# A change to a kernel

A Trainium2 kernel in raw Bass. Each change is traced through the code before it is run; then its result is given, and at the end why.

## The inputs

From the reference program:

~~~python
kernel_name = 'mk_gnn_preln_d4_gnn_r64_623f81'
~~~

The reference program's inputs, by name, type and shape:

~~~text
x: float32 [100000, 64]
src: int32 [25000]
dst: int32 [25000]
edge_attr_32: float32 [25000, 32]
edge_weight: float32 [25000]
edge_weight1: float32 [25000, 1]
L0_gnn_W3: float32 [128, 64]
L0_gnn_b3: float32 [128]
L0_gnn_W4: float32 [64, 128]
L0_gnn_b4: float32 [64]
L1_gnn_t: float32 [1]
L2_gnn_u: float32 [16, 1]
L2_gnn_W1: float32 [97, 128]
L2_gnn_b1: float32 [128]
L2_gnn_W2: float32 [128, 64]
L2_gnn_b2: float32 [64]
L3_gnn_W: float32 [64, 128]
L3_gnn_b: float32 [64]
~~~

## The kernel

This version passes the check below. Parts that the changes do not touch are left out, as marked.

~~~python
import concourse.bass as bass
from concourse import mybir
from contextlib import ExitStack
N, C, E = 100000, 64, 25000
HID = 128
ATTR = 32
P = 125
T = E // P
U = 4
CE = U * P
CHUNKS = T // U
PAIRS = CHUNKS // 2
ND = N // P
HALF = ND // 2
GC = 2 * U
# ... lines 16 to 22 stand in the diff
TW = C + 1
LISTS = 5
LIST_U = {k: 4 if k < 3 else 2 if k < 5 else 1 for k in range(2, LISTS + 2)}
U2 = max(LIST_U.values())
NR = P * 209
# ... lines 28 to 39 left out
    for _ in range(N_SUB):
# ... lines 41 to 46 left out
class Chain:
    def __init__(self, eng, sem, base=0):
        self.eng, self.sem, self.base, self.n = eng, sem, base, 0
    def put(self, ins):
        self.n += 1
        ins.then_inc(self.sem, 1)
        return self.n
    def need(self, n):
        self.eng.wait_ge(self.sem, self.base + n)
    def link(self, ins):
        self.need(self.put(ins))
def gnn(nc, x, src_pad, dst_pad, attr, w, w3t, b3, w4t, b4, t_in, u_in, w1, b1, w2, b2, wl3, bl3, ratios, out):
    f32, i32, u8, f16 = mybir.dt.float32, mybir.dt.int32, mybir.dt.uint8, mybir.dt.float16
    ALU, ACT, AX = mybir.AluOpType, mybir.ActivationFunctionType, mybir.AxisListType
# ... lines 61 to 68 stand in the diff
    same_dst, same_src = (nc.dram_tensor(n, [E], u8).ap() for n in ("same_dst", "same_src"))
    srcs_pad = nc.dram_tensor("sorted_src", [E + 2], f32).ap()
    terms = [nc.dram_tensor(f"terms{i}", [NR, TW], f32).ap() for i in range(4)]
    series = nc.dram_tensor("series_by_place", [NR, C], f32).ap()
    lists = {k: nc.dram_tensor(f"list{k}", [NR, 4], f32).ap() for k in range(2, LISTS + 2)}
    tile_rows = lambda a: a.rearrange("(r e) -> r e", e=2 * P)
    tile_major = lambda a: a.rearrange("(t p) -> p t", p=P)
    chunk_rows = lambda a, c: a[bass.ds(c * CE, CE), :].rearrange("(u p) f -> p u f", p=P)
    ctx = ExitStack()
    with ctx:
        ctx.enter_context(nc.allow_non_contiguous_dma("index columns and broadcasts"))
        def alloc(stack):
            used = []
            def sem(name):
                used.append(nc.alloc_semaphore(name))
                return used[-1]
# ... lines 85 to 91 left out
        sb = lambda name, shape, dt=f32: ctx.enter_context(nc.sbuf_tensor(name, shape, dt))
        two = [ctx.enter_context(nc.psum_tensor(f"banks{i}", [128, 2, 512], f32)) for i in range(4)]
        bank = [two[i // 2][:, i % 2, :] for i in range(8)]
        pool_went_on, pe_went_on = (ctx.enter_context(nc.semaphore(n)) for n in ("pool_went_on", "pe_went_on"))
        filled = ctx.enter_context(nc.semaphore("filled"))
        ident = sb("ident", [128, 128])
# ... lines 98 to 104 stand in the diff
        srcS_end, x3_i, place2_i = (sb(n, [P, T], i32) for n in ("srcS_end", "x3_i", "place2_i"))
        XQ = sb("xq", [P, T, C])
        mask_d = sb("mask_d", [C, E], u8)
        head = sb("head", [P, T, HEAD])
# ... lines 109 to 115 left out
        zero_rows = sb("zero_rows", [P, U * C])
# ... lines 117 to 126 left out
        one = sb("one", [P, 1])
# ... lines 128 to 132 left out
        def brd(a, n, f=C):
            return a.unsqueeze(2).to_broadcast([P, n, f])
        def rows(a, n):
            return a.unsqueeze(1).to_broadcast([P, n, a.shape[-1]])
        def exists(n, m, k):
            return not isinstance(m, int) or 0 <= 2 * m + k < n
        def pipeline(eng, turn, n, ahead, behind, first=None):
            lo, hi = (behind + 1) // 2, (n - ahead) // 2
            for g in range(-ahead if first is None else first, 2 * lo):
                turn(0, g)
            with eng.Fori(0, hi - lo) as j:
                turn(j + lo, 0)
                turn(j + lo, 1)
            for k in range(n + behind - 2 * hi):
                turn(hi, k)
# ... lines 148 to 182 left out
        r3 = lambda a, n=U: a[:, :].rearrange("p (u f) -> p u f", u=n)
        def prows(ps, f=C):
            return ps[0:P, 0:U * f].rearrange("p (u f) -> p u f", f=f)
        with ExitStack() as st:
            sb, sem, sems = alloc(st)
# ... lines 188 to 190 left out
            key = [sb("srcF", [P, T]), sb("dstF", [P, T])]
            hi, lo = [sb(f"hi{k}", [P, T]) for k in range(2)], [sb(f"lo{k}", [P, T]) for k in range(2)]
            q_i, tmp, tmp2 = sb("q_i", [P, T], i32), sb("tmp", [P, T]), sb("tmp2", [P, T])
# ... lines 194 to 199 left out
            words = sb("words", [P, ND, NW])
# ... lines 201 to 206 stand in the diff
            src_ready, x_got, empty_ready, hi_T, hi_r = (sem(n) for n in ("src_ready", "x_gathered", "empty_ready", "hi_T", "hi_ready"))
            hist = [bank[0], bank[1], bank[2], bank[3]]
            loaded, built, stored = sem("loaded"), sem("built"), sem("stored")
# ... lines 210 to 217 left out
            with nc.Block() as block:
# ... lines 219 to 249 left out
                def _(pool):
                    pool.memset(ident[:, :], 0.0).then_inc(built, 1)
                    pool.memset(tri[:, :], 1.0).then_inc(built, 1)
                    pool.memset(sentinel[:, :], -1.0).then_inc(built, 1)
                    pool.memset(earlier[:, :], 1.0).then_inc(built, 1)
                    pool.iota(iota_i[:, :], pattern=[[1, ND]], base=0, channel_multiplier=0).then_inc(built, 1)
# ... lines 256 to 262 stand in the diff
                                       pattern=[[1, P]], channel_multiplier=-1).then_inc(built, 1)
                    pool.affine_select(out=tri_lt[:, :], in_=tri_lt[:, :], compare_op=ALU.is_gt, fill=0.0, base=0,
                                       pattern=[[-1, P]], channel_multiplier=1).then_inc(built, 1)
# ... lines 266 to 272 stand in the diff
                        pool.indirect_dma_start(out=XQ[:, t, :], out_offset=None, in_=x,
                                                in_offset=bass.IndirectOffsetOnAxis(ap=src_i[:, t:t + 1], axis=0)).then_inc(x_got, 16)
                    pool.wait_ge(x_got, 16 * T)
# ... lines 276 to 282 stand in the diff
                        for part in PARTS:
                            act.dma_start(table.rearrange("(p c) f -> p (c f)", p=P).rearrange("p (k z) -> p k z", z=width)[part, :, :],
                                          zeros[part, 0:width].unsqueeze(1).to_broadcast([part.stop - part.start, n // width, width])).then_inc(filled, 16)
# ... lines 286 to 301 stand in the diff
                            ins = pe.transpose(bank[5 + k // 2][0:P, (k % 2 * 2 + i) * (T // 2):(k % 2 * 2 + i + 1) * (T // 2)],
# ... lines 303 to 306 left out
                    with pe.Fori(0, T // 2 - 1) as j:
# ... lines 308 to 333 left out
                def _(dve):
# ... lines 335 to 341 left out
                    dve.memset(zero_rows[:, :], 0.0)
                    dve.memset(ones[:, :], 1.0)
# ... lines 344 to 350 stand in the diff
                    dve.tensor_tensor(out=same[:, :], in0=dst_row[:, :], in1=dst_row0[:, :], op=ALU.is_equal).then_inc(same_ready, 1)
# ... lines 352 to 367 left out
                    for k, key_i in enumerate((src_i, dst_i)):
# ... lines 369 to 377 left out
                        link(dve.tensor_tensor(out=hi[k][:, :], in0=hi[k][:, :], in1=tmp[:, :], op=ALU.subtract))
                        link(dve.scalar_tensor_tensor(out=lo[k][:, :], in0=hi[k][:, :], scalar=-float(ND), in1=key[k][:, :],
                                                      op0=ALU.mult, op1=ALU.add))
                        link(dve.tensor_scalar(tmp[:, :], lo[k][:, :], float(ND), None, ALU.is_ge))
                        link(dve.tensor_tensor(out=hi[k][:, :], in0=hi[k][:, :], in1=tmp[:, :], op=ALU.add))
                        link(dve.scalar_tensor_tensor(out=lo[k][:, :], in0=hi[k][:, :], scalar=-float(ND), in1=key[k][:, :],
# ... lines 384 to 395 stand in the diff
                    with dve.Fori(0, T // 2) as j:
                        for b in range(2):
                            t = j * 2 + b
                            dve.wait_ge(hot_used[b], j)
                            for k in range(2):
                                dve.tensor_scalar(hi_hot[k][b][:, :], iota_hi[:, :], hi[k][:, bass.ds(t, 1)], None, ALU.is_equal)
# ... lines 402 to 449 left out
                self.centred, self.squared, self.var_r, self.std_r = (sems(nm + x) for x in ("centred", "squared", "var", "std"))
# ... lines 451 to 565 left out
        def gather_some(pool, rows_sb, f, table, ix, sem_, limit):
            for u in range(U):
                pool.indirect_dma_start(out=rows_sb[:, u * f:(u + 1) * f], out_offset=None, in_=table,
                                        in_offset=bass.IndirectOffsetOnAxis(ap=ix[:, u:u + 1], axis=0),
                                        bounds_check=limit - 1, oob_is_err=False).then_inc(sem_, 16)
        def scatter(pool, table, ix, rows_sb, f, sem_, limit=N):
# ... lines 572 to 676 left out
        with ExitStack() as st:
# ... lines 678 to 696 left out
            with nc.Block() as block:
# ... lines 698 to 855 left out
                def _(pe):
# ... lines 857 to 890 left out
                    pipeline(pe, turn, CHUNKS, 0, 1)
        with ExitStack() as st:
            sb, sem, sems = alloc(st)
            G, XD, Y, XC, SQ, H = ([sb(f"c2_{n}{b}", [P, U * C]) for b in range(2)] for n in ("g", "xd", "y", "xc", "sq", "h"))
            rec = [sb(f"rec{b}", [P, U * PAYW]) for b in range(2)]
# ... lines 896 to 902 stand in the diff
            nodes = Nodes((sb, sem, sems), 0, CHUNKS)
            with nc.Block() as block:
# ... lines 905 to 926 left out
                def _(sp):
# ... lines 928 to 946 left out
                    def turn(m, k):
                        load_q(m, k + 2)
                        load_rec(m, k + 1)
                        load_xd(m, k + 1)
                        nodes.load_x(sp, m, k + 2)
                        if exists(CHUNKS, m, k - 1):
# ... lines 953 to 963 stand in the diff
# ... lines 964 to 968 left out
                    def turn(m, k):
# ... lines 970 to 972 left out
                        cols = bass.ds(c * U, U)
# ... lines 974 to 994 left out
                        if now:
# ... lines 996 to 998 left out
                            if exists(CHUNKS, m, k - 2):
# ... lines 1000 to 1006 stand in the diff
                def _(act):
                    def gather_index(m, k):
                        if exists(CHUNKS, m, k):
                            b = k % 2
                            if exists(CHUNKS, m, k - 2):
                                act.wait_ge(got[b], (m + k // 2) * (16 * U))
                            act.activation(ixj[b][:, :], head[:, bass.ds((2 * m + k) * U, U), JD], ACT.Copy).then_inc(ix_r, 1)
                    def record(m, k):
                        if exists(CHUNKS, m, k):
                            b = k % 2
                            cols = bass.ds((2 * m + k) * U, U)
# ... lines 1018 to 1047 left out
                    def turn(m, k):
                        c, b = 2 * m + k, k % 2
                        if exists(CHUNKS, m, k):
                            pe.wait_ge(s_r, c + 1)
                            if exists(CHUNKS, m, k - 1):
                                pe.wait_ge(y_r, c)
                            back(pe, bank[1], S[b], C, s_back)
                        nodes.turn_h(pe, m, k)
                        forward(m, k + 1)
                        nodes.first_layer(pe, m, k)
                        nodes.second_layer(pe, m, k)
                    pipeline(pe, turn, CHUNKS, 1, 0)
        mask_s = ctx.enter_context(nc.sbuf_tensor("mask_s", [TW, E], u8))
        with ExitStack() as st:
# ... lines 1062 to 1064 left out
            recs = sb("recs", [P, T, RCNT])
# ... lines 1066 to 1071 left out
            with nc.Block() as block:
# ... lines 1073 to 1086 left out
                def _(dve):
                    dve.wait_ge(recs_in, 16)
# ... lines 1089 to 1094 stand in the diff
                    ch.link(dve.tensor_tensor(out=tmp[:, :], in0=tmp[:, :], in1=head[:, :, OWN], op=ALU.mult))
                    ch.link(dve.tensor_tensor(out=x3_i[:, :], in0=tmp[:, :], in1=head[:, :, JD], op=ALU.add))
                    dve.wait_ge(row_mm, 1)
                    dve.tensor_copy(cur[:, :], bank[2][0:T // 2, 0:2 * P]).then_inc(row_r, 1)
                    dve.wait_ge(rows_in, 32)
# ... lines 1100 to 1135 left out
        with ExitStack() as st:
            sb, sem, sems = alloc(st)
            G = [sb(f"t1_g{b}", [P, U * C]) for b in range(2)]
            M, TR = ([sb(f"t1_{n}{b}", [P, U * TW]) for b in range(2)] for n in ("m", "tr"))
# ... lines 1140 to 1145 left out
            got, lr_sent, stored, x1_in, base_stored = (sems(f"t1_{n}") for n in ("gathered", "list_sent", "stored", "x1_in", "base_stored"))
# ... lines 1147 to 1150 left out
            with nc.Block() as block:
                @block.gpsimd
                def _(pool):
                    def turn(m, k):
                        c, b, q = 2 * m + k, k % 2, m + k // 2
                        if exists(CHUNKS, m, k):
                            pool.wait_ge(ix_r, c + 1)
                            if exists(CHUNKS, m, k - 2):
                                pool.wait_ge(m_r, c - 1)
                            pool.sem_inc(pool_went_on, 1)
                            gather(pool, G[b], C, h1, ixs[b], got[b])
                            pool.wait_ge(lr_r, c + 1)
                            pool.sem_inc(pool_went_on, 1)
                            scatter(pool, lists[2], ixl_t[b], lrec[b], 4, lr_sent[b], E + 1)
                    pipeline(pool, turn, CHUNKS, 0, 1)
                    for b in range(2):
                        pool.wait_ge(lr_sent[b], 16 * U * PAIRS)
# ... lines 1168 to 1247 left out
                def _(act):
                    def indices(m, k):
                        if exists(CHUNKS, m, k):
                            b, q = k % 2, m + k // 2
                            cols = bass.ds((2 * m + k) * U, U)
                            if exists(CHUNKS, m, k - 2):
                                act.wait_ge(got[b], q * (16 * U))
                            act.activation(ixs[b][:, :], dend_i[:, cols], ACT.Copy).then_inc(ix_r, 1)
                            if exists(CHUNKS, m, k - 2):
                                act.wait_ge(lr_sent[b], q * (16 * U))
# ... lines 1258 to 1264 stand in the diff
                        nodes.stds(act, m, k)
                        indices(m, k + 2)
                        if now:
                            act.wait_ge(s_back, c + 1)
                            if exists(CHUNKS, m, k - 2):
                                act.wait_ge(stored[b], q * 32)
# ... lines 1271 to 1290 left out
                    def turn(m, k):
                        c, b = 2 * m + k, k % 2
                        if exists(CHUNKS, m, k):
                            pe.wait_ge(s_r, c + 1)
                            if exists(CHUNKS, m, k - 1):
                                pe.wait_ge(row_r, c)
                            back(pe, bank[1], S[b], TW, s_back)
                        nodes.turn_h(pe, m, k)
                        nodes.first_layer(pe, m, k)
                        forward(m, k + 1)
                        nodes.second_layer(pe, m, k)
                    pipeline(pe, turn, CHUNKS, 1, 0)
        for k in range(2, LISTS + 1):
            UL, CL = LIST_U[k], LIST_U[k] * P
            with ExitStack() as s2:
# ... lines 1306 to 1311 left out
                G, M, TR = tl("g", [P, UL * TW]), tl("m", [P, UL * TW]), tl("tr", [P, UL * TW])
# ... lines 1313 to 1315 left out
                base = sb(nm + "base", [P, 1])
# ... lines 1317 to 1326 left out
                    def _(sp):
                        def load(c, b, used):
                            sp.wait_ge(ix_r[b], used)
                            sp.wait_ge(rec_used[b], used)
                            for buf, shift, w_ in ((R, 1, 4), (prv_own, 0, 1), (nxt_own, 2, 1)):
                                sp.dma_start(buf[b][:, :, :], lin[bass.ds(c * CL + shift, CL), 0:w_]
                                             .rearrange("(u p) f -> p u f", p=P)).then_inc(rows_in[b], 16)
                        load(0, 0, 0)
                        with sp.Fori(0, pairs_of(sp)) as j:
                            load(j * 2 + 1, 1, j)
                            load(j * 2 + 2, 0, j + 1)
                    @block.gpsimd
                    def _(pool):
                        def gathers(b, n):
                            pool.wait_ge(ix_r[b], n + 1)
                            pool.wait_ge(m_r[b], n)
                            pool.sem_inc(pool_went_on, 1)
                            for u in range(UL):
                                pool.indirect_dma_start(out=G[b][:, u * TW:(u + 1) * TW], out_offset=None, in_=tin,
                                                        in_offset=bass.IndirectOffsetOnAxis(ap=gix[b][:, u:u + 1], axis=0))\
                                    .then_inc(got[b], 16)
# ... lines 1348 to 1426 left out
                    def _(act):
                        with act.Fori(0, pairs_of(act)) as j:
                            for b in range(2):
                                act.wait_ge(mT[b], j + 1)
                                act.activation(MKT[b][:, :], bank[4 * b + 1][0:TW, 0:CL], ACT.Copy).then_inc(mk_r[b], 1)
# ... lines 1432 to 1455 left out
        with nc.If(left > P), ExitStack() as st:
# ... lines 1457 to 1459 left out
            for first, STEPS in ((2, TERMS // 2), (2 + TERMS // 2, TERMS // 2 - 1)):
                with ExitStack() as s2:
                    sb, sem, sems = alloc(s2)
                    G, TR = ([sb(f"tk{first}_{n}{b}", [P, U * TW]) for b in range(2)] for n in ("g", "tr"))
                    M = [sb(f"tk{first}_m{b}", [P, U * C]) for b in range(2)]
# ... lines 1465 to 1576 left out
                    def _(sp):
                        sp.dma_start(edge_rows(series), DEL[:, :, :]).then_inc(series_out, 16)
                        sp.dma_start(terms[3][0:E, :].rearrange("(p c) f -> p (c f)", p=P).rearrange("p (k z) -> p k z", z=2 * P),
                                     zero_rows[:, 0:2 * P].unsqueeze(1).to_broadcast([P, T * TW // (2 * P), 2 * P])).then_inc(series_out, 16)
                        sp.wait_ge(series_out, 32)
        with nc.Else():
            with ExitStack() as s2:
# ... lines 1584 to 1587 left out
                G, X, ACC, DL = sb("tl_g", [P, TW]), sb("tl_x", [P, C]), sb("tl_acc", [P, C]), sb("tl_dl", [P, C])
# ... lines 1589 to 1594 left out
                    def _(sp):
                        sp.dma_start(R[:, :], last[1:1 + P, :]).then_inc(rows_in, 16)
                        sp.dma_start(nxt_own[:, :], last[2:2 + P, 0:1]).then_inc(rows_in, 16)
                    @block.gpsimd
                    def _(pool):
                        pool.wait_ge(ix_r, 1)
                        pool.indirect_dma_start(out=G[:, :], out_offset=None, in_=terms[2 * ((LISTS + 1) % 2)],
                                                in_offset=bass.IndirectOffsetOnAxis(ap=gix[:, 0:1], axis=0)).then_inc(got, 16)
                        pool.wait_ge(dl_r, 1)
                        pool.indirect_dma_start(out=series, out_offset=bass.IndirectOffsetOnAxis(ap=tix[:, 0:1], axis=0),
                                                in_=DL[:, :], in_offset=None, compute_op=ALU.add).then_inc(added, 16)
                        pool.wait_ge(added, 16)
                    @block.tensor
                    def _(pe):
                        pe.wait_ge(rows_in, 32)
                        pe.transpose(bank[0][0:P, 0:P], R[:, 1:2].to_broadcast([P, P]), ident[0:P, 0:P])
                        pe.transpose(bank[1][0:P, 0:P], R[:, 0:1].to_broadcast([P, P]), ident[0:P, 0:P]).then_inc(keys_T, 1)
                        with pe.Fori(0, TERMS - LISTS - 1) as i:
                            pe.wait_ge(x_r, i + 1)
                            pe.matmul(bank[2][0:P, 0:C], MT[:, :], X[:, :], start=True, stop=True).then_inc(g_mm, 1)
                        pe.wait_ge(x_r, TERMS - LISTS + 1)
                        pe.matmul(bank[3][0:P, 0:C], SEG[:, :], ACC[:, :], start=True, stop=True).then_inc(sums_mm, 1)
# ... lines 1617 to 1644 left out
        with ExitStack() as s2:
            sb, sem, sems = alloc(s2)
            B0, H, O, D, D2 = ([sb(f"l2_{n}{b}", [P, U * C]) for b in range(2)] for n in ("base", "delta", "o", "series", "second"))
# ... lines 1648 to 1655 left out
            ixe_r, a_in, a_T, sum_r, sc_r, mean_r, z_mm, z_r, l2_mm, o_r, sent, kept = (sems(f"l2_{n}") for n in (
                "ixe_ready", "attr_in", "attr_T", "sums", "scanned", "mean", "z_mm", "z", "rows_mm", "rows", "sent", "kept"))
            d_in, d_used, delta_r = sems("l2_series_in"), sems("l2_series_used"), sems("l2_delta")
            dl, rl, m1 = sem("l2_sums_link"), sem("l2_rows_link"), sem("l2_zero")
            with nc.Block() as block:
                @block.gpsimd
                def _(pool):
                    with pool.Fori(0, PAIRS) as j:
                        for b in range(2):
                            pool.wait_ge(o_r[b], j + 1)
                            pool.wait_ge(ixe_r[b], j + 1)
                            pool.sem_inc(pool_went_on, 1)
                            scatter(pool, out, ixe[b], O[b], C, sent[b])
                    for b in range(2):
                        pool.wait_ge(sent[b], 16 * U * PAIRS)
                @block.sync
                def _(sp):
                    def turn(m, k):
# ... lines 1674 to 1683 stand in the diff
                            sp.dma_start(r3(D2[b]), chunk_rows(terms[3], c)[:, :, 0:C]).then_inc(d_in[b], 16)
                        if exists(CHUNKS, m, k - 2):
                            c, b, q = 2 * m + k - 2, k % 2, m + (k - 2) // 2
                            sp.wait_ge(delta_r[b], q + 1)
                            sp.dma_start(chunk_rows(delta_src, c), r3(H[b])).then_inc(kept[b], 16)
# ... lines 1689 to 1694 left out
                def _(dve):
# ... lines 1696 to 1701 left out
                    def turn(m, k):
# ... lines 1703 to 1720 left out
                        if exists(CHUNKS, m, k - 1):
# ... lines 1722 to 1731 left out
                            if exists(CHUNKS, m, k - 3):
                                dve.wait_ge(sent[b], q * (16 * U))
                            dve.tensor_tensor(out=O[b][:, :], in0=H[b][:, :], in1=B0[b][:, :], op=ALU.add).then_inc(o_r[b], 1)
                            assert ch.n == KR
# ... lines 1736 to 1742 stand in the diff
                            act.wait_ge(l2_mm[b], q)
                        act.activation(Z[b][:, :], bank[4 * b + 1][0:HID, 0:CE], ACT.Relu, bias=b1u[:, :]).then_inc(z_r[b], 1)
# ... lines 1745 to 1751 stand in the diff
                        if exists(CHUNKS, m, k + 1):
                            b, q = (k + 1) % 2, m + (k + 1) // 2
                            pe.wait_ge(a_in[b], q * 32 + 32)
# ... lines 1755 to 1757 left out
                            for u in range(U):
                                at = slice(u * P, (u + 1) * P)
# ... lines 1760 to 1762 left out
                        if exists(CHUNKS, m, k):
# ... lines 1764 to 1767 left out
                            if exists(CHUNKS, m, k - 2):
                                pe.wait_ge(o_r[b], q)
                            for u in range(U):
                                ins = pe.matmul(bank[4 * b + 2][0:P, u * C:(u + 1) * C], Z[b][:, u * P:(u + 1) * P], w2_sb[:, :], start=True, stop=True)
                            ins.then_inc(l2_mm[b], 1)
# ... lines 1773 to 1814 stand in the diff
            s_, v_, sd_, rs_ = ([sb(f"l3_{n}{b}", [P, 2 * U]) for b in range(2)] for n in ("sum", "var", "std", "rstd"))
# ... lines 1816 to 1822 stand in the diff
            rU = lambda a: r3(a, 2 * U)
            with nc.Block() as block:
                @block.gpsimd
                def _(pool):
                    def turn(m, k):
# ... lines 1828 to 1834 left out
                        if exists(CHUNKS, m, k - 3):
                            b, q = (k - 3) % 2, m + (k - 3) // 2
                            pool.wait_ge(o_r[b], q + 1)
                            pool.wait_ge(ixe_r[b], q + 1)
                            pool.sem_inc(pool_went_on, 1)
                            scatter(pool, out, ixe[b], O[b], C, sent[b])
# ... lines 1841 to 1846 stand in the diff
                        ins = dve.memset(MX[b][:, :], 0.0)
# ... lines 1848 to 1850 left out
                    def turn(m, k):
                        now, ahead = exists(CHUNKS, m, k), exists(CHUNKS, m, k + 1)
                        b, q = k % 2, m + k // 2
                        a, qa = (k + 1) % 2, m + (k + 1) // 2
# ... lines 1855 to 1861 stand in the diff
                            ch.need(summed)
                            dve.scalar_tensor_tensor(out=rU(XC[a]), in0=brd(s_[a][:, :], 2 * U), scalar=-1.0 / C, in1=rU(G[a]),
                                                     op0=ALU.mult, op1=ALU.add).then_inc(centred[a], 1)
# ... lines 1865 to 1873 stand in the diff
                            ln_var(dve, rU(SQ[a]), v_[a][:, :]).then_inc(var_r[a], 1)
                            dve.wait_ge(std_r[a], qa + 1)
                            if exists(CHUNKS, m, k - 1):
                                dve.wait_ge(hT_mm[a], qa)
                            ln_relu(dve, ch.link, sd_[a][:, :], rs_[a][:, :], rU(XC[a]), rU(H[a]), 2 * U).then_inc(h_r[a], 1)
# ... lines 1879 to 1892 left out
                def _(act):
                    def indices(c, i):
                        act.activation(ixs[i][:, :], x3_i[:, bass.ds(c * U, U)], ACT.Copy).then_inc(ix_r[i], 1)
                    def turn(m, k):
                        now, ahead = exists(CHUNKS, m, k), exists(CHUNKS, m, k + 1)
# ... lines 1898 to 1906 stand in the diff
                            act.wait_ge(centred[a], qa + 1)
                            ln_square(act, XC[a][:, :], SQ[a][:, :]).then_inc(squared[a], 1)
                            act.wait_ge(var_r[a], qa + 1)
# ... lines 1910 to 1922 left out
                        if exists(CHUNKS, m, k - 1):
                            c, qc = (k - 1) % 2, m + (k - 1) // 2
# ... lines 1925 to 1958 left out
def kernel(x, src, dst, edge_attr_32, edge_weight, edge_weight1, L0_gnn_W3, L0_gnn_b3, L0_gnn_W4, L0_gnn_b4, L1_gnn_t,
# ... lines 1960 to 1971 left out
    for name in _INS:
        a = np.ascontiguousarray(given[name])
        arrays[f"in_{name}"] = a
        args.append(nc.dram_tensor(f"in_{name}", a.shape, mb.dt.from_np(a.dtype), kind="ExternalInput").ap())
# ... lines 1976 to 1979 left out
~~~

## The check

Each version is built for the chip and then run in the instruction-level simulator with its race detector on. The run must end, and the outputs must be finite and agree with the reference within bounds. A version can fail by a data race, a semaphore race, a deadlock, NaN or inf, wrong values, a read of memory that it has not written, or a refusal by the build. The simulator fills memory that was never written with NaN and refuses most reads of bytes that still belong to an earlier tile.

## Change 1, to the kernel above

~~~diff
--- before.py
+++ after.py
@@ -16,7 +16,7 @@
 GN = ND // GC
 HEAD = 8
 PAYW = HEAD + ATTR + C
-SRC, DST, WT, GI, DEND, OWN, JD, RCNT = range(HEAD)
+SRC, END, WT, GI, DEND, OWN, JD, RCNT = range(HEAD)
 N_SUB, M_TERMS = 4, 20
 TERMS = N_SUB * M_TERMS
 EPS = 1e-5
@@ -61,8 +61,9 @@
     ratios_py = taylor_ratios()
     by_edge = lambda n: nc.dram_tensor(n, [E, C], f32).ap()
     h1, x_dst, qs_dst, q_own, x1_own = (by_edge(n) for n in ("h1_by_edge", "x_dst_by_edge", "qs_dst_by_edge", "q_own_by_edge", "x1_own_by_edge"))
-    base_src, delta_src = by_edge("base_by_place"), by_edge("delta_by_place")
-    x3 = nc.dram_tensor("x3_by_run", [2 * E, C], f32).ap()
+    base_src = by_edge("base_by_place")
+    delta_src = nc.dram_tensor("delta_by_place", [E + P, C], f32).ap()
+    x3 = nc.dram_tensor("x3_by_run", [2 * E + 2 * U2 * P, C], f32).ap()
     hi_rows = nc.dram_tensor("hi_by_edge", [E], f32).ap()
     node_words = nc.dram_tensor("node_words", [N, NW], f32).ap()
     pay = nc.dram_tensor("sorted_edges", [E, PAYW], f32).ap()
@@ -98,7 +99,7 @@
         src_i, dst_i = sb("src_i", [P, T], i32), sb("dst_i", [P, T], i32)
         dst_end = sb("dst_end", [P, T], i32)
         dinv_d = sb("dinv_d", [P, T])
-        w_s = sb("w_s", [P, T])
+        w_s, patch_at, none_f = sb("w_s", [P, T]), sb("patch_at", [P, T]), sb("none_f", [P, 2 * U2])
         own = sb("own", [P, T])
         counts = [sb(f"count{k}", [1, 2], i32) for k in range(LISTS + 2)]
         gi_i, dend_i = sb("gi_i", [P, T], i32), sb("dend_i", [P, T], i32)
@@ -201,6 +202,7 @@
             endp_n, dend_n, dinv_n = words[:, :, 0], words[:, :, 1], words[:, :, 3]
             offs = sb("offs", [P, 1])
             pid_i = sb("pid_i", [P, 1], i32)
+            edge_i, none_i = sb("edge_i", [P, T], i32), sb("none_i", [P, 2 * U2], i32)
             hi_row = sb("hi_row", [T // 2, 2 * P])
             sentinel = sb("sentinel", [1, 2])
             zeros, none = sb("zeros", [P, ZW]), sb("none", [P, NR // P, 4])
@@ -256,7 +258,9 @@
                     pool.iota(pid_i[:, :], pattern=[[1, 1]], base=0, channel_multiplier=1).then_inc(built, 1)
                     pool.iota(nowhere_i[:, :], pattern=[[P, 2 * U2]], base=NOWHERE, channel_multiplier=1).then_inc(built, 1)
                     pool.iota(starts_i[:, :], pattern=[[2 * P, T // 2]], base=0, channel_multiplier=0).then_inc(built, 1)
-                    pool.wait_ge(built, 8)
+                    pool.iota(edge_i[:, :], pattern=[[P, T]], base=0, channel_multiplier=1).then_inc(built, 1)
+                    pool.iota(none_i[:, :], pattern=[[P, 2 * U2]], base=2 * E, channel_multiplier=1).then_inc(built, 1)
+                    pool.wait_ge(built, 10)
                     pool.affine_select(out=ident[:, :], in_=ident[:, :], compare_op=ALU.not_equal, fill=1.0, base=0,
                                        pattern=[[-1, 128]], channel_multiplier=1).then_inc(built, 1)
                     pool.affine_select(out=tri[:, :], in_=tri[:, :], compare_op=ALU.is_gt, fill=0.0, base=0,
@@ -266,7 +270,8 @@
                     pool.memset(zeros[:, :], 0.0).then_inc(empty_ready, 1)
                     pool.memset(none[:, :, 0:1], -1.0).then_inc(empty_ready, 1)
                     pool.memset(none[:, :, 1:2], float(E)).then_inc(empty_ready, 1)
-                    pool.memset(none[:, :, 2:4], 0.0).then_inc(empty_ready, 1)
+                    pool.memset(none[:, :, 2:3], 0.0).then_inc(empty_ready, 1)
+                    pool.memset(none[:, :, 3:4], float(2 * E)).then_inc(empty_ready, 1)
                     pool.wait_ge(src_ready, 1)
                     pool.sem_inc(pool_went_on, 1)
                     for t in range(T):
@@ -276,7 +281,7 @@
                 @block.scalar
                 def _(act):
                     act.wait_ge(loaded, NLOAD)
-                    act.wait_ge(empty_ready, 4)
+                    act.wait_ge(empty_ready, 5)
                     for table in (terms[0], terms[2], terms[3]):
                         n = NR // P * table.shape[1]
                         width = table.shape[1] * FILL
@@ -286,16 +291,18 @@
                     for table in (terms[1], series):
                         width = (NR - E) // P * table.shape[1]
                         act.dma_start(table[E:NR, :].rearrange("(p c) f -> p (c f)", p=P), zeros[:, 0:width]).then_inc(filled, 16)
+                    act.dma_start(delta_src[E:E + P, :], zeros[:, 0:C]).then_inc(filled, 16)
+                    act.dma_start(x3[2 * E:2 * E + 2 * U2 * P, :].rearrange("(p c) f -> p (c f)", p=P), zeros[:, 0:2 * U2 * C]).then_inc(filled, 16)
                     for table in lists.values():
                         act.dma_start(table.rearrange("(p c) f -> p c f", p=P), none[:, :, :]).then_inc(filled, 16)
                     act.wait_ge(hist_done, 1)
                     for a in range(2):
                         ins = act.activation(dinv_n[:, a * HALF:(a + 1) * HALF], hist[2 + a][0:P, 0:HALF], ACT.Sqrt, bias=one[:, :])
                     ins.then_inc(head_ready, 1)
-                    act.wait_ge(filled, 16 * (2 * 3 + 2 + len(lists)))
+                    act.wait_ge(filled, 16 * (2 * 3 + 4 + len(lists)))
                 @block.tensor
                 def _(pe):
-                    pe.wait_ge(built, 11)
+                    pe.wait_ge(built, 13)
                     pe.wait_ge(rows_r, 1)
                     for k in range(4):
                         for i in range(2):
@@ -344,7 +351,7 @@
                     dve.memset(ones_pp[:, :], 1.0)
                     dve.memset(ones_t[:, :], 1.0)
                     dve.wait_ge(loaded, NLOAD)
-                    dve.wait_ge(built, 11)
+                    dve.wait_ge(built, 13)
                     dve.tensor_tensor(out=by_row[2][:, :], in0=dst_row[:, :], in1=dst_row2[:, :], op=ALU.not_equal)
                     dve.tensor_copy(by_row[0][:, :], src_row[:, :])
                     dve.tensor_copy(by_row[1][:, :], dst_row[:, :]).then_inc(rows_r, 1)
@@ -384,12 +391,16 @@
                                                       op0=ALU.mult, op1=ALU.add))
                     for i, a in enumerate((key[0], hi[0], lo[0])):
                         dve.tensor_copy(khl[:, :, i], a[:, :])
+                    dve.tensor_copy(none_f[:, :], none_i[:, :])
                     link(dve.tensor_copy(turned(tmp[:, :]), cols_of(2)))
                     link(dve.scalar_tensor_tensor(out=tmp2[:, :], in0=key[1][:, :], scalar=-float(N), in1=tmp[:, :],
                                                   op0=ALU.add, op1=ALU.mult))
                     link(dve.tensor_scalar(dst_end[:, :], tmp2[:, :], float(N), None, ALU.add))
                     dve.tensor_copy(head[:, :, SRC], key[0][:, :])
-                    dve.tensor_copy(head[:, :, DST], key[1][:, :])
+                    link(dve.tensor_copy(head[:, :, END], edge_i[:, :]))
+                    link(dve.tensor_scalar(head[:, :, END], head[:, :, END], -2.0 * E, None, ALU.add))
+                    link(dve.tensor_tensor(out=head[:, :, END], in0=head[:, :, END], in1=tmp[:, :], op=ALU.mult))
+                    link(dve.tensor_scalar(head[:, :, END], head[:, :, END], 2.0 * E, None, ALU.add))
                     link(dve.tensor_scalar(turned(head[:, :, WT]), cols_of(3), scale[:, 0:1], None, ALU.mult))
                     dve.wait_ge(c0_mm, 1)
                     link(dve.tensor_tensor(out=c0B[:, :], in0=bank[4][0:P, 0:C], in1=b2B[:, :], op=ALU.add))
@@ -896,7 +907,7 @@
             s_, v_, sd_, rs_ = ([sb(f"c2_{n}{b}", [P, U]) for b in range(2)] for n in ("sum", "var", "std", "rstd"))
             S = [sb(f"c2_s{b}", [C, CE]) for b in range(2)]
             ixj, ixp = ([sb(f"c2_{n}{b}", [P, U], i32) for b in range(2)] for n in ("ixj", "ixp"))
-            q_in, got, xd_in, rec_in, sent, h_stored = (sems(f"c2_{n}") for n in ("q_in", "gathered", "xd_in", "rec_in", "rec_sent", "h_stored"))
+            q_in, got, xd_in, rec_in, sent, h_stored, x_stored = (sems(f"c2_{n}") for n in ("q_in", "gathered", "xd_in", "rec_in", "rec_sent", "h_stored", "x_stored"))
             ix_r, rec_r, gT, s_r, s_back, y_r, centred, squared, var_r, std_r, h_r, base_r = (sem(f"c2_{n}") for n in (
                 "ix_ready", "rec_head", "gT", "scanned", "sums_back", "y", "centred", "squared", "var", "std", "h", "base"))
             dl, m1 = sem("c2_link"), sem("c2_zero")
@@ -953,11 +964,14 @@
                             c, b = 2 * m + k - 1, (k - 1) % 2
                             sp.wait_ge(h_r, c + 1)
                             sp.dma_start(chunk_rows(h1, c), r3(H[b])).then_inc(h_stored[b], 16)
+                            sp.wait_ge(base_r, c + 1)
+                            sp.dma_start(chunk_rows(x3[0:E, :], c), XQ[:, bass.ds(c * U, U), :]).then_inc(x_stored[b], 16)
                         nodes.store(sp, m, k - 2)
                         nodes.load_xb(sp, m, k + 1)
                     pipeline(sp, turn, CHUNKS, 2, 2)
                     for b in range(2):
                         sp.wait_ge(h_stored[b], 16 * PAIRS)
+                        sp.wait_ge(x_stored[b], 16 * PAIRS)
                     nodes.all_stored(sp)
                 @block.vector
                 def _(dve):
@@ -1000,7 +1014,7 @@
                                 dve.wait_ge(h_stored[b], q * 16)
                             ln_relu(dve, ch.link, sd_[b][:, :], rs_[b][:, :], r3(XC[b]), r3(H[b]), U).then_inc(h_r, 1)
                             dve.wait_ge(h_r, c + 1)
-                            dve.tensor_tensor(out=XQ[:, cols, :], in0=r3(H[b]), in1=r3(Y[b]), op=ALU.add)
+                            dve.tensor_tensor(out=XQ[:, cols, :], in0=r3(H[b]), in1=r3(Y[b]), op=ALU.add).then_inc(base_r, 1)
                             assert ch.n == K, ch.n
                     pipeline(dve, turn, CHUNKS, 1, 2)
                 @block.scalar
@@ -1089,6 +1103,7 @@
                     ch = Chain(dve, dl)
                     dve.tensor_copy(gi_i[:, :], recs[:, :, GI])
                     dve.tensor_copy(w_s[:, :], recs[:, :, WT])
+                    dve.tensor_copy(patch_at[:, :], recs[:, :, END])
                     dve.tensor_copy(own[:, :], recs[:, :, OWN])
                     dve.tensor_copy(dend_i[:, :], recs[:, :, DEND])
                     ch.link(dve.tensor_scalar(tmp[:, :], head[:, :, JD], float(E), None, ALU.is_ge))
@@ -1258,7 +1273,8 @@
                             act.activation(ixl_t[b][:, :], place2_i[:, cols], ACT.Copy)
                             act.activation(r3(lrec[b])[:, :, 0], own[:, cols], ACT.Copy)
                             act.activation(r3(lrec[b])[:, :, 1], gi_i[:, cols], ACT.Copy)
-                            act.activation(r3(lrec[b])[:, :, 2:4], brd(w_s[:, cols], U, 2), ACT.Copy).then_inc(lr_r, 1)
+                            act.activation(r3(lrec[b])[:, :, 2], w_s[:, cols], ACT.Copy)
+                            act.activation(r3(lrec[b])[:, :, 3], patch_at[:, cols], ACT.Copy).then_inc(lr_r, 1)
                     def turn(m, k):
                         now = exists(CHUNKS, m, k)
                         c, b, q = 2 * m + k, k % 2, m + k // 2
@@ -1674,10 +1690,6 @@
                         if exists(CHUNKS, m, k):
                             c, b, q = 2 * m + k, k % 2, m + k // 2
                             if exists(CHUNKS, m, k - 2):
-                                sp.wait_ge(a_T[b], q)
-                            sp.dma_start(r3(AR[b])[:, :, 0:1 + ATTR], chunk_rows(pay, c)[:, :, RCNT:HEAD + ATTR]).then_inc(a_in[b], 16)
-                            sp.dma_start(r3(AR[b])[:, :, 1 + ATTR:], chunk_rows(pay, c)[:, :, HEAD:HEAD + ATTR]).then_inc(a_in[b], 16)
-                            if exists(CHUNKS, m, k - 2):
                                 sp.wait_ge(o_r[b], q)
                             sp.dma_start(r3(D[b]), chunk_rows(series, c)).then_inc(d_in[b], 16)
                             sp.dma_start(r3(B0[b]), chunk_rows(base_src, c)).then_inc(d_in[b], 16)
@@ -1736,7 +1748,17 @@
                     pipeline(dve, turn, CHUNKS, 0, 1)
                 @block.scalar
                 def _(act):
-                    def turn(m, k):
+                    def load_attr(m, k):
+                        if exists(CHUNKS, m, k):
+                            c, b, q = 2 * m + k, k % 2, m + k // 2
+                            if exists(CHUNKS, m, k - 2):
+                                act.wait_ge(a_T[b], q)
+                            act.dma_start(r3(AR[b])[:, :, 0:1 + ATTR], chunk_rows(pay, c)[:, :, RCNT:HEAD + ATTR]).then_inc(a_in[b], 16)
+                            act.dma_start(r3(AR[b])[:, :, 1 + ATTR:], chunk_rows(pay, c)[:, :, HEAD:HEAD + ATTR]).then_inc(a_in[b], 16)
+                    def turn(m, k):
+                        load_attr(m, k + 2)
+                        if not exists(CHUNKS, m, k):
+                            return
                         c, b, q = 2 * m + k, k % 2, m + k // 2
                         act.wait_ge(z_mm[b], q + 1)
                         if exists(CHUNKS, m, k - 2):
@@ -1745,7 +1767,7 @@
                         if exists(CHUNKS, m, k - 2):
                             act.wait_ge(sent[b], q * (16 * U))
                         act.activation(ixe[b][:, :], srcS_end[:, bass.ds(c * U, U)], ACT.Copy).then_inc(ixe_r[b], 1)
-                    pipeline(act, turn, CHUNKS, 0, 0)
+                    pipeline(act, turn, CHUNKS, 2, 0)
                 @block.tensor
                 def _(pe):
                     def turn(m, k):
@@ -1773,42 +1795,52 @@
                     pipeline(pe, turn, CHUNKS, 1, 0)
         with ExitStack() as s2:
             sb, sem, sems = alloc(s2)
-            G = [sb(f"pt_g{b}", [P, U * C]) for b in range(2)]
-            ixg = [sb(f"pt_ix{b}", [P, U], i32) for b in range(2)]
-            empty, got, used, stored = (sems(f"pt_{n}") for n in ("empty", "gathered", "used", "stored"))
+            UL, CL = LIST_U[2], LIST_U[2] * P
+            R, G = [sb(f"pt_rec{b}", [P, UL, 4]) for b in range(2)], [sb(f"pt_g{b}", [P, UL * C]) for b in range(2)]
+            ixg, ixp = ([sb(f"pt_{n}{b}", [P, UL], i32) for b in range(2)] for n in ("ix_delta", "ix_row"))
+            flag, at = ([sb(f"pt_{n}{b}", [P, UL]) for b in range(2)] for n in ("flag", "at"))
+            dl = sem("pt_link")
+            rows_in, ix_r, got, sent = (sems(f"pt_{n}") for n in ("rows_in", "indices", "gathered", "sent"))
+            pairs_of = lambda eng: eng.value_load(counts[2][0:1, 0:1], min_val=1, max_val=T // (2 * UL))
             with nc.Block() as block:
+                @block.sync
+                def _(sp):
+                    with sp.Fori(0, pairs_of(sp)) as j:
+                        for b in range(2):
+                            sp.wait_ge(ix_r[b], j)
+                            sp.dma_start(R[b][:, :, :], lists[2][bass.ds((j * 2 + b) * CL + 1, CL), :].rearrange("(u p) f -> p u f", p=P)).then_inc(rows_in[b], 16)
+                @block.vector
+                def _(dve):
+                    with dve.Fori(0, pairs_of(dve)) as j:
+                        for b in range(2):
+                            dve.wait_ge(rows_in[b], j * 16 + 16)
+                            dve.wait_ge(sent[b], j * (16 * UL))
+                            dve.tensor_copy(ixg[b][:, :], R[b][:, :, 1])
+                            ch = Chain(dve, dl, (j * 2 + b) * 2)
+                            dve.tensor_tensor(out=at[b][:, :], in0=R[b][:, :, 3], in1=none_f[:, b * UL:(b + 1) * UL], op=ALU.subtract)
+                            ch.link(dve.tensor_scalar(flag[b][:, :], R[b][:, :, 3], 2.0 * E, None, ALU.is_lt))
+                            ch.link(dve.tensor_tensor(out=at[b][:, :], in0=at[b][:, :], in1=flag[b][:, :], op=ALU.mult))
+                            dve.tensor_tensor(out=ixp[b][:, :], in0=at[b][:, :], in1=none_f[:, b * UL:(b + 1) * UL], op=ALU.add).then_inc(ix_r[b], 1)
                 @block.gpsimd
                 def _(pool):
-                    with pool.Fori(0, PAIRS) as j:
-                        for b in range(2):
-                            pool.wait_ge(empty[b], j + 1)
-                            pool.sem_inc(pool_went_on, 1)
-                            gather_some(pool, G[b], C, delta_src, ixg[b], got[b], E)
-                @block.scalar
-                def _(act):
-                    def turn(m, k):
-                        c, b, q = 2 * m + k, k % 2, m + k // 2
-                        if exists(CHUNKS, m, k - 2):
-                            act.wait_ge(used[b], q)
-                        act.activation(G[b][:, :], zero_rows[:, :], ACT.Copy)
-                        act.activation(ixg[b][:, :], head[:, bass.ds(c * U, U), GI], ACT.Copy).then_inc(empty[b], 1)
-                    pipeline(act, turn, CHUNKS, 0, 0)
-                @block.vector
-                def _(dve):
-                    with dve.Fori(0, PAIRS) as j:
-                        for b in range(2):
-                            cols = bass.ds((j * 2 + b) * U, U)
-                            dve.wait_ge(got[b], j * (16 * U) + 16 * U)
-                            dve.tensor_tensor(out=XQ[:, cols, :], in0=XQ[:, cols, :], in1=r3(G[b]), op=ALU.add).then_inc(used[b], 1)
-                @block.sync
-                def _(sp):
-                    with sp.Fori(0, PAIRS) as j:
-                        for b in range(2):
-                            c = j * 2 + b
-                            sp.wait_ge(used[b], j + 1)
-                            sp.dma_start(chunk_rows(x3[0:E, :], c), XQ[:, bass.ds(c * U, U), :]).then_inc(stored[b], 16)
-                    for b in range(2):
-                        sp.wait_ge(stored[b], 16 * PAIRS)
+                    def gathers(b, n):
+                        pool.wait_ge(ix_r[b], n + 1)
+                        pool.sem_inc(pool_went_on, 1)
+                        for u in range(UL):
+                            pool.indirect_dma_start(out=G[b][:, u * C:(u + 1) * C], out_offset=None, in_=delta_src,
+                                                    in_offset=bass.IndirectOffsetOnAxis(ap=ixg[b][:, u:u + 1], axis=0)).then_inc(got[b], 16)
+                    def adds(b, n):
+                        pool.wait_ge(got[b], n * (16 * UL) + 16 * UL)
+                        pool.sem_inc(pool_went_on, 1)
+                        for u in range(UL):
+                            pool.indirect_dma_start(out=x3, out_offset=bass.IndirectOffsetOnAxis(ap=ixp[b][:, u:u + 1], axis=0),
+                                                    in_=G[b][:, u * C:(u + 1) * C], in_offset=None, compute_op=ALU.add).then_inc(sent[b], 16)
+                    with pool.Fori(0, pairs_of(pool)) as j:
+                        gathers(0, j)
+                        gathers(1, j)
+                        adds(0, j)
+                        adds(1, j)
+                    pool.drain()
         with ExitStack() as s2:
             sb, sem, sems = alloc(s2)
             G, XC, SQ, H = ([sb(f"l3_{n}{b}", [P, 2 * U * C]) for b in range(2)] for n in ("g", "xc", "sq", "h"))
@@ -1816,7 +1848,8 @@
             ixs, ixe = ([sb(f"l3_{n}{b}", [P, U], i32) for b in range(2)] for n in ("ixs", "ixe"))
             HT = [[sb(f"l3_hT{k}{b}", [C, CE]) for b in range(2)] for k in range(2)]
             MX, BM, XT, R = ([sb(f"l3_{n}{b}", [C, CE]) for b in range(2)] for n in ("max", "big", "uv", "r"))
-            O = [sb(f"l3_o{b}", [P, U * C]) for b in range(2)]
+            O, XI = [sb(f"l3_o{b}", [P, U * C]) for b in range(2)], [sb(f"l3_xi{b}", [P, U * C]) for b in range(2)]
+            xi_in = sems("l3_xi_in")
             ix_r, got, centred, squared, var_r, std_r, h_r, hT_mm, hT_r, uv_mm, big_r, mx_r, sum_r, r_r, r_back, o_r, kept, ixe_r, sent = (sems(f"l3_{n}") for n in (
                 "ix_ready", "gathered", "centred", "squared", "var", "std", "h", "hT_mm", "hT", "uv_mm", "big", "max", "sum", "relu", "back", "rows", "kept", "ixe_ready", "sent"))
             dl, m1 = sem("l3_link"), sem("l3_zero")
@@ -1841,6 +1874,20 @@
                     pipeline(pool, turn, CHUNKS, 0, 3)
                     for b in range(2):
                         pool.wait_ge(sent[b], 16 * U * PAIRS)
+                @block.sync
+                def _(sp):
+                    def turn(m, k):
+                        if exists(CHUNKS, m, k + 2):
+                            b, q = k % 2, m + k // 2 + 1
+                            if exists(CHUNKS, m, k):
+                                sp.wait_ge(centred[b], q)
+                            sp.dma_start(rU(G[b])[:, U:2 * U, :], chunk_rows(x3[0:E, :], 2 * m + k + 2)).then_inc(kept[b], 16)
+                        if exists(CHUNKS, m, k):
+                            b, q = k % 2, m + k // 2
+                            if exists(CHUNKS, m, k - 2):
+                                sp.wait_ge(o_r[b], q)
+                            sp.dma_start(r3(XI[b]), chunk_rows(x3[0:E, :], 2 * m + k)).then_inc(xi_in[b], 16)
+                    pipeline(sp, turn, CHUNKS, 2, 0)
                 @block.vector
                 def _(dve):
                     for b in range(2):
@@ -1855,7 +1902,7 @@
                         ch = Chain(dve, dl, (2 * m + k + 1) * K)
                         if ahead:
                             dve.wait_ge(got[a], qa * (16 * U) + 16 * U)
-                            dve.wait_ge(kept[a], qa + 1)
+                            dve.wait_ge(kept[a], qa * 16 + 16)
                             summed = ch.put(dve.tensor_reduce(out=s_[a][:, :], in_=rU(G[a]), axis=AX.X, op=ALU.add))
                             dve.tensor_scalar(BM[a][:, :], mask_d[0:C, bass.ds((2 * m + k + 1) * CE, CE)], 1.0, BIG, ALU.subtract, ALU.mult)\
                                .then_inc(big_r[a], 1)
@@ -1865,9 +1912,10 @@
                         if exists(CHUNKS, m, k - 1):
                             c, qc = (k - 1) % 2, m + (k - 1) // 2
                             dve.wait_ge(r_back[c], qc + 1)
+                            dve.wait_ge(xi_in[c], qc * 16 + 16)
                             if exists(CHUNKS, m, k - 3):
                                 dve.wait_ge(sent[c], qc * (16 * U))
-                            dve.tensor_tensor(out=r3(O[c]), in0=XQ[:, bass.ds((2 * m + k - 1) * U, U), :], in1=prows(bank[4 * c]), op=ALU.add)\
+                            dve.tensor_tensor(out=r3(O[c]), in0=r3(XI[c]), in1=prows(bank[4 * c]), op=ALU.add)\
                                .then_inc(o_r[c], 1)
                         if ahead:
                             dve.wait_ge(squared[a], qa + 1)
@@ -1898,9 +1946,6 @@
                         b, q = k % 2, m + k // 2
                         a, qa = (k + 1) % 2, m + (k + 1) // 2
                         if ahead:
-                            if exists(CHUNKS, m, k - 1):
-                                act.wait_ge(centred[a], qa)
-                            act.activation(rU(G[a])[:, U:2 * U, :], XQ[:, bass.ds((2 * m + k + 1) * U, U), :], ACT.Copy).then_inc(kept[a], 1)
                             act.wait_ge(got[a], qa * (16 * U) + 16 * U)
                             if exists(CHUNKS, m, k + 3):
                                 indices(2 * m + k + 3, a)
~~~

### Trace

1. The hunks in order.
 - Constants: column 1 of `head` is renamed `DST`→`END`.
 - DRAM: `delta_src` grows to E+P rows and `x3` to 2E+1000 rows.
 - SBUF: new `patch_at`, `none_f`, `edge_i`, `none_i`.
 - Pool: two more iotas (`built` 8→10, 11→13) and one more memset (`empty_ready` 4→5).
 - ACT fills: two more, `filled` count 2→4.
 - DVE: computes `head[..., END]`.
 - c2: `base_r` increment, and a store of `XQ` into `x3[0:E]` with `x_stored`.
 - `patch_at` is copied from `recs`, and list 2 column 3 becomes `patch_at`.
 - l2: the `AR` loads move from SP to ACT.
 - pt: rewritten as a loop over list 2 with an accumulating DMA into `x3`.
 - l3: SP loads `G[:, U:2U]` and `XI` from `x3`; the ACT copy is removed.

2. Do the setup counts agree? The printed Pool increments are ident, tri, sentinel, earlier, iota_i, pid_i, nowhere_i and starts_i, which is 8. Two iotas give 10 and three selects give 13. `empty_ready` is zeros plus columns 0, 1, 2 and 3, which is 5. The fills are 6 table parts, 2 tails, 2 new ones and the lists, matching `2 * 3 + 4 + len(lists)`. The x3 tail is 1000 rows = 125×8, or 512 values per partition. `zeros` already serves 9×65 = 585, so it is wide enough.

3. Is `END` right? `edge_i` at (p,t) is 125t+p. `tmp` holds the flag from `cols_of(2)`. The result is (e−50000)·flag+50000, so e at a run end and 50000 elsewhere, exact in fp32. Each step is linked, and `tmp` is not rewritten between the printed lines. `edge_i` is covered by `dve.wait_ge(built, 13)`. This agrees with the `dst_end` form beside it.

4. c2 store: is XQ complete when it is read? The add now carries `.then_inc(base_r, 1)`, and SP waits `base_r, c + 1`. The chunk layout (u p) matches column cU+u. Chunk 0 waits 1, chunk 25 waits 26, chunk 49 waits 50. Each parity makes 25 stores, and `16 * PAIRS` is waited at the end. Whether left-out lines also increment the old name `base_r` is not shown.

5. List 2 column 3: ACT writes columns 2 and 3, and the increment sits on the last write. Padding rows hold gi = E and place 2E. Row E of `delta_src` is zero-filled. Whether unprinted list code reads column 3 as a weight is not shown.

6. l2 on ACT: `pipeline(act, turn, CHUNKS, 2, 0)` runs g = −2 and −1, loading chunks 0 and 1 and then returning. hi = 24, so trip j loads 2j+2 and 2j+3 after `a_T[b] >= j+1`. Trip 23 loads 48 and 49, and the tail loads nothing because 50 and 51 do not exist. Could ACT block itself? It waits for the transpose of chunk k before handling chunk k. The PE does that transpose in its turn k−1, ahead of `z_mm`, which ACT would need anyway. No cycle appears. `a_in` gets 32 per chunk, matching `q * 32 + 32`.

7. pt loop, j = 0. SP passes `ix_r >= 0` and loads R from row b·500+1. DVE waits `rows_in` 16 and `sent` 0. The chain base is 0 then 2 over the two parities, with two links each, so waits 1, 2, 3, 4; trip j starts at 4j. The final add increments `ix_r`. Pool gathers four times (`got` 64) and adds four times (`sent` 64). At j = 1, DVE waits `sent >= 64`, so `ixp`, `ixg` and `G` are free. Could dummy rows collide? `none_f` is 50000+125·col+p, with columns 0–3 for b = 0 and 4–7 for b = 1. One DMA has distinct rows, and reuse of the same b is separated by `sent`. Real rows appear once each, being distinct run ends. Bounds: the highest is 50000+875+124 = 50999, inside 51000. The list read at 25 pairs ends at row 25000, inside NR.

8. Last trip of pt, say J−1. `adds(0, J-1)` and `adds(1, J-1)` issue eight accumulating DMAs into `x3`. The wait `dve.wait_ge(sent[b], j * (16 * UL))` reaches only 64(J−1), so it covers trip J−2. The total 64J is awaited by nobody: Pool runs only `pool.drain()`, and SP and DVE end without a `sent` wait. Does the drain cover the writes? The Trainium skill's PSUM page says a drain waits for the engine to go idle. Its DMA page (DMA: Bandwidth & Descriptors) puts the transfer on the 16 SDMA engines and gives the completion semaphore as the ordering a kernel author has. By those statements the drain ends descriptor work on Pool, not the write into `x3`. The removed block had `sp.wait_ge(stored[b], 16 * PAIRS)`, and that wait goes with it.

9. Who reads those rows next? In l3, SP turn −2 issues `chunk_rows(x3[0:E, :], 0)` with no wait, and Pool gathers `x3` by `ixs`. The unfinished adds can name any run end, chunk 0 included. Left-out exit lines of `alloc` may treat the semaphores; they are not printed.

10. l3 counts: SP turn (j,0) waits `centred[0] >= j+1`, which is chunk 2j, then loads 2j+2. DVE waits `kept >= 16qa+16`. `XI` waits `o_r >= q`, and DVE waits `xi_in >= 16qc+16`. SP turn k−2 supplies both things that DVE turn k−1 needs, so no cycle forms. The removed ACT `centred` wait guarded only its own copy; Pool's guard lines are not printed.

11. Weighing. The counts, indices and pipelines close. What stays open is the end of pt, where the last accumulating DMAs into `x3` are followed by readers with no completion wait, only a drain. The race is present in every run unless the drain or the block end also joins Pool's DMA traffic, which no printed line establishes. The forecast is a data race on `x3`, held with moderate confidence.

Verdict before the run: it fails with a data race (chance of passing: 45 in 100).

### Result

The version passed the check. It also gave the right result on a Trainium2 chip.

## Why change 1 passed

A near version failed with a data race:

~~~text
RaceCondition: Single-core race (core 0)
READ(x3_by_run) without proper synchronization with prior op WRITE(x3_by_run) that updates pt_sent_0 to 16, but this READ only waited on pt_sent_0 >= 0 since its last clear or decrement (2250 increments before that are not counted). Both are SDMA packets (numbered per (queue, engine) ring, over the whole run, in the order their producers registered them): prior is packet #2035 on SWDGE queue 0 (qPoolDynamic) engine 0; current is packet #2036 on SWDGE queue 0 (qPoolDynamic) engine 4: different SDMA engines of one queue, and nothing but a waited semaphore orders packets across engines. Remedy: w [cut]
[cut]
~~~

From that version to this one:

~~~diff
--- before.py
+++ after.py
@@ -64,5 +64,5 @@
     base_src = by_edge("base_by_place")
     delta_src = nc.dram_tensor("delta_by_place", [E + P, C], f32).ap()
-    x3 = nc.dram_tensor("x3_by_run", [2 * E + P, C], f32).ap()
+    x3 = nc.dram_tensor("x3_by_run", [2 * E + 2 * U2 * P, C], f32).ap()
     hi_rows = nc.dram_tensor("hi_by_edge", [E], f32).ap()
     node_words = nc.dram_tensor("node_words", [N, NW], f32).ap()
@@ -100,5 +100,5 @@
         dst_end = sb("dst_end", [P, T], i32)
         dinv_d = sb("dinv_d", [P, T])
-        w_s, patch_at, none_f = sb("w_s", [P, T]), sb("patch_at", [P, T]), sb("none_f", [P, 1])
+        w_s, patch_at, none_f = sb("w_s", [P, T]), sb("patch_at", [P, T]), sb("none_f", [P, 2 * U2])
         own = sb("own", [P, T])
         counts = [sb(f"count{k}", [1, 2], i32) for k in range(LISTS + 2)]
@@ -203,5 +203,5 @@
             offs = sb("offs", [P, 1])
             pid_i = sb("pid_i", [P, 1], i32)
-            edge_i, none_i = sb("edge_i", [P, T], i32), sb("none_i", [P, 1], i32)
+            edge_i, none_i = sb("edge_i", [P, T], i32), sb("none_i", [P, 2 * U2], i32)
             hi_row = sb("hi_row", [T // 2, 2 * P])
             sentinel = sb("sentinel", [1, 2])
@@ -260,5 +260,5 @@
                     pool.iota(starts_i[:, :], pattern=[[2 * P, T // 2]], base=0, channel_multiplier=0).then_inc(built, 1)
                     pool.iota(edge_i[:, :], pattern=[[P, T]], base=0, channel_multiplier=1).then_inc(built, 1)
-                    pool.iota(none_i[:, :], pattern=[[1, 1]], base=2 * E, channel_multiplier=1).then_inc(built, 1)
+                    pool.iota(none_i[:, :], pattern=[[P, 2 * U2]], base=2 * E, channel_multiplier=1).then_inc(built, 1)
                     pool.wait_ge(built, 10)
                     pool.affine_select(out=ident[:, :], in_=ident[:, :], compare_op=ALU.not_equal, fill=1.0, base=0,
@@ -292,6 +292,6 @@
                         width = (NR - E) // P * table.shape[1]
                         act.dma_start(table[E:NR, :].rearrange("(p c) f -> p (c f)", p=P), zeros[:, 0:width]).then_inc(filled, 16)
-                    for table, at in ((x3, 2 * E), (delta_src, E)):
-                        act.dma_start(table[at:at + P, :], zeros[:, 0:C]).then_inc(filled, 16)
+                    act.dma_start(delta_src[E:E + P, :], zeros[:, 0:C]).then_inc(filled, 16)
+                    act.dma_start(x3[2 * E:2 * E + 2 * U2 * P, :].rearrange("(p c) f -> p (c f)", p=P), zeros[:, 0:2 * U2 * C]).then_inc(filled, 16)
                     for table in lists.values():
                         act.dma_start(table.rearrange("(p c) f -> p c f", p=P), none[:, :, :]).then_inc(filled, 16)
@@ -1818,8 +1818,8 @@
                             dve.tensor_copy(ixg[b][:, :], R[b][:, :, 1])
                             ch = Chain(dve, dl, (j * 2 + b) * 2)
-                            dve.tensor_scalar(at[b][:, :], R[b][:, :, 3], none_f[:, 0:1], None, ALU.subtract)
+                            dve.tensor_tensor(out=at[b][:, :], in0=R[b][:, :, 3], in1=none_f[:, b * UL:(b + 1) * UL], op=ALU.subtract)
                             ch.link(dve.tensor_scalar(flag[b][:, :], R[b][:, :, 3], 2.0 * E, None, ALU.is_lt))
                             ch.link(dve.tensor_tensor(out=at[b][:, :], in0=at[b][:, :], in1=flag[b][:, :], op=ALU.mult))
-                            dve.tensor_scalar(ixp[b][:, :], at[b][:, :], none_f[:, 0:1], None, ALU.add).then_inc(ix_r[b], 1)
+                            dve.tensor_tensor(out=ixp[b][:, :], in0=at[b][:, :], in1=none_f[:, b * UL:(b + 1) * UL], op=ALU.add).then_inc(ix_r[b], 1)
                 @block.gpsimd
                 def _(pool):
~~~

The riskiest place is the set of accumulating DMAs in `adds`. Each one reads rows of `x3` and writes them later, and up to eight are issued per trip with no wait among those of one parity. Entries that are not run ends need dummy rows. In the near version every column took `none_f[:, 0:1]`, so partition p always aimed at row 2E+p, whatever u or b.

The message shows an accumulate's READ of `x3_by_run` against the WRITE that brings `pt_sent_0` to 16, on SDMA engines 0 and 4. Which two adds form the pair is not printed; two neighbouring `u` adds of b = 0 fit. The differing lines change only the dummy rows, so the shared dummy row is the fault that the repair removes.

The ordering rule is in both the message and the Trainium skill's DMA page: a waited semaphore orders such packets, on different SDMA engines of one queue, and sharing the queue does not. The page adds that an accumulate holds nothing between its read and its write.

Here `pattern=[[P, 2 * U2]], base=2 * E` and `none_f[:, b * UL:(b + 1) * UL]` give the eight (b, u) columns disjoint groups of 125 rows, 50000 to 50999, inside the enlarged and zero-filled `x3`. Reuse in the next trip follows `dve.wait_ge(sent[b], j * (16 * UL))` and then `ix_r`. Real rows are distinct run ends.

The last adds are followed only by `pool.drain()` and the end of the block. The check accepted this. Whether the drain alone does it, or the exit lines left out, is not shown.

The trace in hindsight. Steps 8 and 9 went wrong. From "The total 64J is awaited by nobody" they moved to a race with the l3 loads, and step 11 called it "present in every run unless" something joined the DMA traffic. Step 8 inferred, from pages that do not cover the case, that `pool.drain()` followed by the end of the block leaves Pool's own DMAs open. The DMA page makes the completion semaphore the ordering between DMAs. It does not say what a drain on the Pool queue does for software-generated DMAs, so the page did not settle the point. The printed clue was the explicit `pool.drain()`, placed after the loop whose trip count is read at run time. That clue made the race a possibility, not a certainty.

Step 7 did reach the place that separates the two versions, and its rows (50000 upward, last 50999) recount correctly. Its stated reason was thin: it named distinct rows within "One DMA" and reuse of one b, but not the four unwaited adds of one parity, which its own 125·col formula closes. The other counts hold.

To carry over. When several accumulating DMAs are in flight without a wait between them, check that their targets are disjoint across every column and buffer, the dummy rows for inactive entries included. A final `drain` on the Pool queue, in place of a semaphore wait for Pool's own DMAs, is an open question to weigh, not a proven race.
